# A change to a kernel

A Trainium2 kernel in raw Bass. Each change is traced through the code before it is run; then its result is given, and at the end why.

## The inputs

From the reference program:

~~~python
kernel_name = 'mk_adaln_attn_ffn_d1_seqx_r8_0cfcb1'
~~~

The reference program's inputs, by name, type and shape:

~~~text
x: float32 [8, 128, 128]
cond_1024: float32 [8, 128]
L0_cond_Wx: float32 [128, 128]
L0_cond_Wh: float32 [128, 128]
L0_cond_b: float32 [128]
L0_attn_latent_w: float32 [128, 36]
L0_attn_latent_b: float32 [36]
L0_attn_Wd_w: float32 [16, 128, 36]
L0_attn_Wd_b: float32 [16, 36]
L0_attn_out_w: float32 [576, 128]
L0_attn_out_b: float32 [128]
L0_cond2_conv_b: float32 [128]
L0_cond2_Wp: float32 [128, 128]
L0_cond2_bp: float32 [128]
L0_cond2_Ws: float32 [128, 64]
L0_cond2_bs: float32 [64]
L0_cond2_A_log: float32 [64]
L0_cond2_dt_log: float32 [64]
L0_cond2_Wo: float32 [64, 128]
L0_cond2_bo: float32 [128]
L0_ffn_Wqkv: float32 [6, 128, 3072]
L0_ffn_q_scale: float32 [6, 64]
L0_ffn_k_scale: float32 [6, 64]
L0_ffn_Wo: float32 [6, 1024, 128]
L0_ffn_ln_g: float32 [6, 128]
L0_ffn_ln_b: float32 [6, 128]
L0_ffn_W1: float32 [6, 128, 682]
L0_ffn_b1: float32 [6, 682]
L0_ffn_W2: float32 [6, 341, 128]
L0_ffn_b2: float32 [6, 128]
~~~

## The kernel

This version passes the check below. Parts that the changes do not touch are left out, as marked.

~~~python
from contextlib import ExitStack
import concourse.bass as bass
import numpy as np
from concourse import mybir
ALU = mybir.AluOpType
ACT = mybir.ActivationFunctionType
AX_X = mybir.AxisListType.X
F32 = mybir.dt.float32
BF16 = mybir.dt.bfloat16
F32R = mybir.dt.float32r
I32 = mybir.dt.int32
P = 128
NB = 8
T = 128
D = 128
MASKED = -1e30
AH, AL = 16, 36
ODD = 64
SN = 64
DEPTH, FH, FD, WIN = 6, 16, 64, 32
INNER = FH * FD
FI = 341
FI_CUTS = [(0, 128), (128, 256), (256, FI)]
HALF = FD // 2
UNITS = DEPTH * NB
PV_CUTS = [(0, 6), (6, 11), (11, 16)]
BANK = 512
TANH_CLAMP = 7.99881172180175781
TANH_SMALL = 0.0004
TANH_N = (-2.76076847742355e-16, 2.00018790482477e-13, -8.60467152213735e-11, 5.12229709037114e-08,
          1.48572235717979e-05, 6.37261928875436e-04, 4.89352455891786e-03)
TANH_Q = (1.19825839466702e-06, 1.18534705686654e-04, 2.26843463243900e-03, 4.89352518554385e-03)
# ... lines 33 to 39 stand in the diff
    inv_freq = (1.0 / 10000.0 ** (half / FD)).astype(np.float32)
    t = np.arange(T, dtype=np.float32)
    freqs = t[:, None] * inv_freq[None, :]
    base = ((half + 0.4 * FD) / (1.4 * FD)).astype(np.float32)
    power = (t - T // 2) / np.float32(WIN // 2)
    scale = (base[None, :] ** power[:, None]).astype(np.float32)
    cos, sin = np.cos(freqs), np.sin(freqs)
    rot = [np.concatenate(a, 1) for a in (
        (cos * scale, cos * scale), (sin * scale, -sin * scale),
        (cos / scale, cos / scale), (sin / scale, -sin / scale))]
    i, j = np.arange(T)[:, None], np.arange(T)[None, :]
    causal = np.where(i >= j, 0.0, MASKED)
    window = np.where((i < j) | (i > j + WIN), MASKED, 0.0)
    shift = (j == i + 1).astype(np.float32)
# ... lines 54 to 59 stand in the diff
def heads_of(tile, n, d=FD):
    return tile.rearrange("p (h d) -> p h d", d=d)
def program(nc, A, out):
    ctx = ExitStack()
    with ctx:
        def sb(name, shape, dt=F32):
            return ctx.enter_context(nc.sbuf_tensor(name, shape, dt))
        def sem(name):
# ... lines 68 to 73 stand in the diff
        masks = sb("masks", [P, 2, BANK], BF16)
        rope = sb("rope", [P, 4, FD])
        x_tok = sb("x_tok", [P, NB, D])
        wx = sb("wx", [D, D])
        wh = sb("wh", [D, D])
        rnn_b = sb("rnn_b", [D, 1])
        ones_row = sb("ones_row", [P, D])
# ... lines 81 to 106 left out
        hT = sb("hT", [D, T + 1, NB])
        xT = sb("xT", [D, T + 1, NB])
        X1 = sb("X1", [P, NB, D])
        X = sb("X", [P, NB, D])
# ... lines 111 to 117 left out
        qT = sb("qT", [P, 8, T])
        kT = sb("kT", [P, 8, T])
# ... lines 120 to 156 left out
        hgT = sb("hgT", [P, 3, T])
        o_fin = sb("o_fin", [P, NB, D])
        w_part = sb("w_part", [P, 2, 2, D], F32R)
        h_now = sb("h_now", [P, NB])
# ... lines 161 to 166 stand in the diff
        f_now = sb("f_now", [P, 2 * NB])
        f_part = sb("f_part", [P, 2 * NB, 2])
        z_sq = sb("z_sq", [P, 2 * NB])
        z_neg = sb("z_neg", [P, 2 * NB])
        z_part = sb("z_part", [P, 2 * NB, 2])
        f_term = sb("f_term", [P, 2 * NB, 5])
        f_tmp = sb("f_tmp", [P, 8, 2 * NB])
        q_term = sb("q_term", [P, NB, 5])
# ... lines 175 to 180 stand in the diff
        adds = [[qkv_w[:, n, 1536 * m:1536 * m + 1536].rearrange("p (n i c) -> p n i c", n=NB, c=3)
                 for m in range(2)] for n in range(2)]
        trace = o_w[:].rearrange("p a k c -> p (a k c)")[:, 0:1536].rearrange("p (n i) -> p n i", n=NB)
        in_x = sem("in_x")
# ... lines 185 to 190 left out
        pool_up = sem("pool_up")
        ones_ready = sem("ones_ready")
        xT_pe = sem("xT_pe")
        xT_sb = sem("xT_sb")
# ... lines 195 to 198 left out
        rnn_const = sem("rnn_const")
        w_split = sem("w_split")
        rnn_op = sem("rnn_op")
        h_ready = sem("h_ready")
        split_done = [sem("split_h"), sem("split_x")]
# ... lines 204 to 210 stand in the diff
        rest_placed = [sem("rest_placed_h"), sem("rest_placed_x")]
        sum_placed = [sem("sum_placed_h"), sem("sum_placed_x")]
        a_q = sem("a_q")
        a_qT = sem("a_qT")
# ... lines 215 to 298 left out
        def value(eng, x):
            return x if isinstance(x, int) else eng.snap(x)
        def place(eng, unit):
            return value(eng, unit % NB), value(eng, unit // NB), value(eng, (unit // NB) % 2)
        def one(tile, n):
            return tile[:, n] if isinstance(n, int) else tile[:, bass.ds(n, 1)].rearrange(
                "p a n -> p (a n)")
        def column(name):
            return A[name].rearrange("(p a) -> p a", a=1)
        def over_rows(ap, n):
            return ap.rearrange("(a n) -> a n", a=1).to_broadcast([P, n])
        @block.sync
        def _(sp):
# ... lines 312 to 317 stand in the diff
            sp.dma_start(masks32[:], A["masks"]).then_inc(in_const, 16)
            sp.dma_start(shift[:], A["shift"]).then_inc(in_const, 16)
            sp.dma_start(rope[:], A["rope"]).then_inc(in_const, 16)
            for n, name in enumerate(("L0_ffn_q_scale", "L0_ffn_k_scale")):
                sp.dma_start(qk_scale[:, n].rearrange("p l d -> p (l d)"),
                             over_rows(A[name].rearrange("l d -> (l d)"), DEPTH * FD)).then_inc(in_const, 16)
            sp.dma_start(wp[:], A["L0_cond2_Wp"]).then_inc(in_const, 16)
            sp.dma_start(conv_b[:], column("L0_cond2_conv_b")).then_inc(in_const, 16)
            sp.dma_start(bp[:], column("L0_cond2_bp")).then_inc(in_const, 16)
            sp.wait_ge(pool_up, 1)
            for at in (0, ODD):
                sp.dma_start(latw[:, at:at + AL], A["L0_attn_latent_w"]).then_inc(in_att, 16)
                sp.dma_start(latb[at:at + AL, :], column("L0_attn_latent_b")).then_inc(in_att, 16)
                sp.dma_start(wd[:, :, at:at + AL],
                             A["L0_attn_Wd_w"].rearrange("(j o) c l -> o c j l", o=2)[at // ODD]).then_inc(in_att, 16)
                sp.dma_start(wdb[at:at + AL, :], A["L0_attn_Wd_b"].rearrange("(j o) l -> o l j", o=2)[at // ODD],
                             allow_slow_non_contiguous=True).then_inc(in_att, 16)
            sp.dma_start(outw[:, 0:4, :], A["L0_attn_out_w"][0:512, :].rearrange("(k p) c -> p k c", p=P)).then_inc(
                in_att, 16)
            sp.dma_start(outw[0:64, 4, :], A["L0_attn_out_w"][512:576, :]).then_inc(in_att, 16)
            sp.dma_start(outb[:], over_rows(A["L0_attn_out_b"], D)).then_inc(in_att, 16)
            sp.dma_start(ws[:], A["L0_cond2_Ws"]).then_inc(in_gate, 16)
            sp.dma_start(bs[:], column("L0_cond2_bs")).then_inc(in_gate, 16)
            sp.dma_start(wo2[:], A["L0_cond2_Wo"]).then_inc(in_gate, 16)
            sp.dma_start(bo2[:], over_rows(A["L0_cond2_bo"], D)).then_inc(in_gate, 16)
            sp.dma_start(gate_z[:, NB * T:NB * T + 1], column("L0_cond2_A_log")).then_inc(in_gate, 16)
            sp.dma_start(gate_z[:, NB * T + 1:NB * T + 2], column("L0_cond2_dt_log")).then_inc(in_gate, 16)
            for src, dst in (("L0_ffn_ln_g", ln_g), ("L0_ffn_ln_b", ln_b)):
                sp.dma_start(dst[:], A[src].rearrange("l c -> c l"), allow_slow_non_contiguous=True).then_inc(in_gate, 16)
            def load_layer(layer, half):
                def row(name):
                    return A[name][bass.ds(layer, 1)]
                for dst, src in (
# ... lines 351 to 353 left out
                    (b1[:, half], row("L0_ffn_b1").to_broadcast([P, 2 * FI])),
                    (w2[:, half, 0:2], row("L0_ffn_W2")[:, 0:256].rearrange("a (k p) c -> p (a k) c", p=P)),
                    (w2[0:FI - 256, half, 2], row("L0_ffn_W2")[:, 256:FI].rearrange("a p c -> p (a c)")),
                    (b2[:, half], row("L0_ffn_b2").to_broadcast([P, D])),
                ):
# ... lines 359 to 365 stand in the diff
            for layer in range(2, DEPTH):
                sp.wait_ge(in_w, LAYER_LOADS * layer)
                sp.wait_ge(x_ready, NB * layer)
                load_layer(layer, layer % 2)
            sp.wait_ge(fin_ready, 1)
            sp.dma_start(out.rearrange("b t c -> t b c"), o_fin[:]).then_inc(stored, 16)
            sp.wait_ge(stored, 16)
        @block.gpsimd
        def _(pool):
# ... lines 375 to 377 left out
            pool.memset(offset[:, 1:2], OFFSET).then_inc(rnn_const, 1)
            pool.wait_ge(rnn_const, 1)
            for r, c in enumerate(TANH_N):
                pool.memset(coef[:, r, 0:NB], c)
            for r, c in enumerate(TANH_Q):
                pool.memset(coef[:, r + len(TANH_N) - len(TANH_Q), NB:2 * NB], c)
            for n in range(2):
                pool.memset(guess[n][:, :, 0:1], OFFSET)
            pool.memset(f_tmp[:], 0.0).then_inc(rnn_const, 1)
            pool.memset(wd[:], 0.0)
            pool.memset(latw[:], 0.0)
            pool.memset(wdb[:], 0.0)
            pool.memset(latb[:], 0.0)
# ... lines 391 to 397 stand in the diff
            pool.memset(eps[:], 1e-5)
            pool.memset(x1T[:], 0.0)
            pool.memset(xsT[:], 0.0)
            pool.memset(decay[:], 1.0).then_inc(pool_up, 1)
            pool.wait_ge(pool_up, 2)
            pool.memset(decay[:, :, 0:1], 0.0)
            for layer in range(DEPTH):
                for n in range(2):
                    pool.tensor_tensor(rope_l[:, layer, 2 * n:2 * n + 2, :], rope[:, 2 * n:2 * n + 2, :],
                                       qk_scale[:, n, layer, :].unsqueeze(1).to_broadcast([P, 2, FD]), ALU.mult)
# ... lines 408 to 442 stand in the diff
                               ALU.add).then_inc(pool_up, 1)
            def keep(i, par, new, mid, old, ahead):
                if mid:
# ... lines 446 to 448 left out
            def slot(i, par, new, score, mid, old, ahead):
                def link(ins, semaphore, count):
                    ins.then_inc(semaphore, 1)
                    pool.wait_ge(semaphore, count)
                i = value(pool, i)
                def chunk(c):
# ... lines 455 to 457 left out
                    o, c_, s_ = (r.rearrange("p (h s d) -> p h s d", s=2, d=HALF)
                                 for r in (qk[:, c, :], rot_c[:, c % 2, :], rot_s[:, c % 2, :]))
                    pool.tensor_tensor(o, c_, s_[:, :, ::-1, :], ALU.add).then_inc(rot_sum, 1)
                    heads_summed = value(pool, four + (c + 1))
                    pool.wait_ge(pool_up, 1)
# ... lines 463 to 467 left out
                    pool.tensor_tensor(heads_of(qk[:, c, :], 8), heads_of(qk[:, c, :], 8),
                                       rs[:, c, :].unsqueeze(2).to_broadcast([P, 8, FD]),
                                       ALU.mult).then_inc(qk_ready, 1)
                def norm():
# ... lines 472 to 475 left out
                    pool.tensor_tensor(xmb[:, par, :], xm[:, par, :], one(b2, half), ALU.add).then_inc(xmb_ready, 1)
# ... lines 477 to 484 left out
        @block.scalar
        def _(act):
            act.wait_ge(xT_pe, 2)
# ... lines 488 to 510 stand in the diff
                two = value(act, 2 * i)
                def exp(n, sub):
                    act.wait_ge(a_sub, sub)
                    act.activation(prob[:, 1024 * n:1024 * n + 1024], prob[:, 1024 * n:1024 * n + 1024], ACT.Exp,
                                   scale=float(D // AH) ** -0.5).then_inc(a_exp, 1)
# ... lines 516 to 518 left out
                if new:
                    act.wait_ge(a_kv, i + 1)
                    act.activation(kvT[:, par, :], bank[0:ODD + AL, 7, 0:T], ACT.Identity, bias=latb[:],
                                   scale=1.0).then_inc(a_kvT, 1)
# ... lines 523 to 538 left out
                if old:
# ... lines 540 to 543 left out
                    act.activation(one(gate_c, b), bank[SN:2 * SN, 0, 0:T], ACT.Tanh, bias=bpc[SN:2 * SN, :],
                                   scale=1.0).then_inc(g_pre, 1)
                if mid:
                    act.wait_ge(a_zT, two - 1)
                    act.copy(attT[:, 0:3, :], heads_of(bank[:, 4, 0:3 * T], 3, T)).then_inc(a_zTe, 1)
                    act.wait_ge(a_zT, two)
# ... lines 550 to 557 left out
            act.activation(gate_e[:], gate_e[:], ACT.Exp, scale=-1.0).then_inc(g_a, 1)
            act.wait_ge(g_a, 2)
            act.activation(gate_e[:], gate_e[:], ACT.Ln, bias=1.0).then_inc(g_a, 1)
# ... lines 561 to 567 left out
            def slot(i, par, new, score, mid, old, ahead):
                i = value(act, i)
                four = value(act, 4 * i)
                two = value(act, 2 * i)
# ... lines 572 to 581 left out
                def exp(n, sub):
                    act.wait_ge(s_sub, sub)
                    act.activation(prob[:, 1024 * n:1024 * n + 1024], prob[:, 1024 * n:1024 * n + 1024], ACT.Exp,
                                   scale=8.0).then_inc(s_exp, 1)
# ... lines 586 to 588 left out
                def turned(c):
                    act.wait_ge(qkT_ready, four + (c - 3))
                    dst = (qT, kT)[c % 2]
# ... lines 592 to 600 left out
                if old:
                    layer = place(act, i - 3)[1]
                    act.wait_ge(xnT_ready, i - 2)
                    act.activation(xnT[:], bank[:, 6, 0:T], ACT.Identity, scale=ln_g[:, bass.ds(layer, 1)],
                                   bias=ln_b[:, bass.ds(layer, 1)]).then_inc(xnT_copied, 1)
# ... lines 606 to 621 left out
                act.wait_ge(warm_ready, two + 1)
# ... lines 623 to 630 left out
                if mid:
                    for c in (0, 1):
                        act.wait_ge(attT_ready, two + (c - 3))
# ... lines 634 to 642 left out
                act.wait_ge(warm_ready, two + 2)
# ... lines 644 to 646 left out
            act.copy(warm[:], eye[:, 0:2]).then_inc(warm_ready, 1)
# ... lines 648 to 650 left out
        def _(dve):
            dve.memset(ones_row[:], 1.0).then_inc(ones_ready, 1)
            dve.wait_ge(xT_pe, 1)
# ... lines 654 to 660 stand in the diff
                count[0] += 1
                ins.then_inc(rnn_op, 1)
                return count[0]
            def after(n):
                dve.wait_ge(rnn_op, n)
            def upper(dst, src):
                return step(dve.tensor_scalar(dst.bitcast(I32), src.bitcast(I32), UPPER, None, ALU.bitwise_and))
            def tt(dst, a, b, op):
# ... lines 669 to 737 stand in the diff
                                                    op1=ALU.max))
                after(n_x)
                twice = xc.unsqueeze(1).to_broadcast([P, 2, NB])
                n_z = tt(z_sq[:].rearrange("p (a n) -> p a n", a=2), twice, twice, ALU.mult)
                after(n_m)
                step(dve.tensor_scalar(big, mag, TANH_SMALL, None, ALU.is_ge))
                n_l = step(dve.tensor_scalar(low, mag, TANH_SMALL, None, ALU.is_lt))
                after(n_z)
                n_u = upper(z_part[:, :, 0], z_sq[:])
                step(dve.tensor_scalar(z_neg[:], z_sq[:], -1.0, None, ALU.mult))
                after(n_u)
                n_v = tt(z_part[:, :, 1], z_sq[:], z_part[:, :, 0], ALU.subtract)
                after(n_l)
# ... lines 751 to 757 stand in the diff
                after(tt(q_term[:, :, 0], xc, f_now[:, 0:NB], ALU.mult))
                n_nq = step(dve.scalar_tensor_tensor(out=nq, in0=q_term[:, :, 0], scalar=-1.0, in1=rc, op0=ALU.mult,
                                                     op1=ALU.mult))
                n_q0 = tt(q0, q_term[:, :, 0], rc, ALU.mult)
                n_dl = tt(q_part[:, :, 1], den, q_part[:, :, 0], ALU.subtract)
                after(n_nq)
                n_h = upper(f_part[:, 0:NB, 0], nq)
                after(n_h)
                n_h = tt(f_part[:, 0:NB, 1], nq, f_part[:, 0:NB, 0], ALU.subtract)
                after(n_h)
                n_t = tt(q_term[:, :, 1:5].rearrange("p n (a b) -> p n a b", b=2),
                         f_part[:, 0:NB].unsqueeze(3).to_broadcast([P, NB, 2, 2]),
                         q_part[:].unsqueeze(2).to_broadcast([P, NB, 2, 2]), ALU.mult)
                after(n_t)
                n_t = step(dve.tensor_reduce(res, q_term[:], AX_X, ALU.add))
                after(n_t)
                n_t = tt(mag, res, rc, ALU.mult)
                after(n_t)
                n_t = tt(q, q0, mag, ALU.add)
# ... lines 777 to 785 stand in the diff
                after(upper(w_upper, w[:]))
                dve.tensor_copy(w_part[:, n, 0], w_upper)
# ... lines 788 to 816 stand in the diff
                dve.wait_ge(ready, count + 1)
                dve.tensor_reduce(mx[:, n, :], scores, AX_X, ALU.max).then_inc(done_max, 1)
                dve.wait_ge(done_max, count + 1)
                dve.tensor_tensor(prob[:, 1024 * n:1024 * n + 1024].rearrange("p (h t) -> p h t", t=T), scores,
                                  mx[:, n, :].unsqueeze(2).to_broadcast([P, 8, T]), ALU.subtract).then_inc(done_sub, 1)
            def latent(i, par, new, mid, old, ahead):
                i = value(dve, i)
                if new:
                    for c in (0, 1):
                        dve.wait_ge(a_q, 2 * i + (c + 1))
                        dve.tensor_tensor(qT[0:ODD + AL, 4 * c:4 * c + 4, :], heads_of(bank[0:ODD + AL, c, :], 4, T),
                                          wdb[:, 4 * c:4 * c + 4].unsqueeze(2).to_broadcast([ODD + AL, 4, T]),
                                          ALU.add).then_inc(a_qT, 1)
                    maxima(0, a_s, a_mx, a_sub, 2 * i)
                if mid:
                    for c in (0, 1):
# ... lines 833 to 837 left out
                        dve.tensor_tensor(att[:, 8 * c * AL:8 * (c + 1) * AL].rearrange("p (h d) -> p h d", d=AL),
                                          y[:, :, 0:AL], rd.unsqueeze(2).to_broadcast([P, 8, AL]),
                                          ALU.mult).then_inc(a_norm, 1)
                if new:
                    maxima(1, a_s, a_mx, a_sub, 2 * i + 1)
                if mid:
# ... lines 844 to 847 left out
                    dve.tensor_tensor(x1s[:, 1 - par, :], bank[:, 6, 0:D], one(x_tok, j), ALU.add).then_inc(a_x1, 1)
            dve.wait_ge(in_att, IN_ATT)
            dve.wait_ge(pool_up, 3)
            slots(dve, NB, 3, latent)
            last = [0]
            def link(ins):
                last[0] += 1
                ins.then_inc(g_v, 1)
                dve.wait_ge(g_v, last[0])
# ... lines 857 to 871 left out
            for c in (0, 1):
                dve.wait_ge(g_out, c + 1)
                dve.tensor_tensor(X[:, 4 * c:4 * c + 4, :], heads_of(bank[:, c, :], 4, D),
                                  bo2[:].unsqueeze(1).to_broadcast([P, 4, D]), ALU.add).then_inc(x_ready, NB // 2)
            def slot(i, par, new, score, mid, old, ahead):
# ... lines 877 to 881 left out
                def rotate(c):
# ... lines 883 to 886 left out
                    for n, dst in ((0, rot_c), (1, rot_s)):
                        table = rope_l[:, bass.ds(layer, 1), 2 * (c % 2) + n, :]
                        ins = dve.tensor_tensor(heads_of(dst[:, c % 2, :], 8), head, table.to_broadcast([P, 8, FD]),
# ... lines 890 to 892 left out
                def normalise(c):
# ... lines 894 to 900 left out
                    dve.tensor_tensor(heads_of(att[:, a * FD:b * FD], b - a), o[:, :, 0:FD],
                                      rd.unsqueeze(2).to_broadcast([P, b - a, FD]), ALU.mult).then_inc(att_ready, 1)
# ... lines 903 to 917 left out
                if old:
                    batch_k, _, half_k = place(dve, i - 3)
                    bias = one(b1, half_k)
                    count = value(dve, 2 * i - 5)
                    dve.wait_ge(hg_ready, count)
                    dve.tensor_tensor(gate_in[:], bank[:, 7, 0:FI], bias[:, FI:2 * FI], ALU.add).then_inc(gate_ready, 1)
                    dve.wait_ge(hg_ready, count + 1)
                    dve.tensor_tensor(val[:], bank[:, 6, 0:FI], bias[:, 0:FI], ALU.add).then_inc(val_ready, 1)
                if old:
                    dve.wait_ge(val_ready, i - 2)
                    dve.wait_ge(gelu_ready, i - 2)
                    dve.tensor_tensor(hg[:], val[:], gate_g[:], ALU.mult).then_inc(mul_ready, 1)
                if mid:
                    mine = xm[:, par, :]
                    dve.wait_ge(o_ready, i - 1)
                    dve.tensor_tensor(mine, bank[:, 6, 0:D], one(X, place(dve, i - 2)[0]), ALU.add).then_inc(xm_ready, 1)
# ... lines 934 to 940 left out
                if old:
                    dve.wait_ge(y_ready, i - 2)
                    dve.wait_ge(xmb_ready, i - 2)
                    dve.tensor_tensor(one(X, batch_k), bank[:, 7, 0:D], xmb[:, 1 - par, :], ALU.add).then_inc(x_ready, 1)
                if mid:
                    dve.wait_ge(rstd_ready, i - 1)
                    dve.tensor_scalar(xn[:, 0:64], mine[:, 0:64], mv[:, 0:1], rstd[:, 1:2], ALU.subtract, ALU.mult)
                    dve.tensor_scalar(xn[:, 64:128], bank[:, 6, 0:64], mv[:, 0:1], rstd[:, 1:2], ALU.subtract,
                                      ALU.mult).then_inc(xn_ready, 1)
            slots(dve, UNITS, 4, slot)
            dve.wait_ge(a_kept, NB)
            dve.wait_ge(x_ready, NB + UNITS)
# ... lines 953 to 959 stand in the diff
                ins.then_inc(xT_pe, 1)
            pe.transpose(bank[:, 2, 0:NB], cond[:], eye[0:NB, 0:NB]).then_inc(cond_pe, 1)
            pe.wait_ge(in_const, IN_CONST)
            pe.matmul(bank[:, 3, 0:1], wp[:], conv_b[:], start=True, stop=True).then_inc(bp_pe, 1)
            def times(bnk, n, w, d, half, start, stop):
# ... lines 965 to 980 stand in the diff
                    times(at, n, 0, 1, half, False, False)
                    times(at, n, 1, 0, half, False, False)
                    times(at, n, 1, 1, half, False, True).then_inc(rest_ready[n], 1)
            pe.wait_ge(w_split, 2)
# ... lines 985 to 1005 stand in the diff
                ins.then_inc(done, 1)
            def prob_block(h):
                return 1024 * (h // 8) + 512 * (h % 2) + P * (h % 8 // 2)
            def probs_transposed(c, done):
                for m in range(4):
                    at = prob_block(4 * c + m)
                    ins = pe.transpose(bank[:, 4 + c % 2, m * T:(m + 1) * T], prob[:, at:at + P], eye[:])
                ins.then_inc(done, 1)
# ... lines 1014 to 1016 left out
            def scores(n, q, k, width, done):
                for m in range(4):
                    for odd in (0, 1):
                        rows = slice(64 * odd, 64 * odd + width)
                        ins = pe.matmul(bank[:, 2 + odd, m * T:(m + 1) * T], q[rows, 4 * n + m, :], k(rows, 4 * n + m),
                                        start=False, stop=True, skip_group_check=True)
                ins.then_inc(done, 1)
            def latent(i, par, new, mid, old, ahead):
# ... lines 1025 to 1027 left out
                two = value(pe, 2 * i)
                def probs(c):
                    pe.wait_ge(a_exp, two + (c // 2 - 1))
                    if c >= 2:
                        pe.wait_ge(a_pTe, four + (c - 5))
                    elif old:
                        pe.wait_ge(a_zTe, two + (c - 3))
                    probs_transposed(c, a_pT)
                def all_scores(n):
                    if n == 1 or mid:
                        pe.wait_ge(a_sub, two + n)
                    mask(0)
                    pe.wait_ge(a_qT, two + (n + 1))
                    scores(n, qT, lambda rows, m: kvT[rows, par, :], AL, a_s)
                if new:
# ... lines 1043 to 1046 left out
                    for c in (0, 1):
                        if mid:
                            pe.wait_ge(a_qT, two + (c - 1))
                        if c == 0 and later:
                            pe.wait_ge(g_pre, i - 2)
                        for m in range(4):
                            ins = pe.matmul(bank[0:ODD + AL, c, m * T:(m + 1) * T], wd[:, 4 * c + m, :], hb,
                                            start=True, stop=True)
                        ins.then_inc(a_q, 1)
                    pe.wait_ge(a_kvT, i + 1)
                    pe.transpose(bank[:, 7, T:T + ODD + AL], kvT[:, par, :], eye[0:ODD + AL, 0:ODD + AL]).then_inc(
# ... lines 1058 to 1071 left out
                if mid:
# ... lines 1073 to 1076 left out
                    for c in (0, 1):
                        for h in range(8):
                            ins = pe.matmul(bank[:, 6 + c, h * (AL + 1):(h + 1) * (AL + 1)], probT[:, 8 * c + h, :],
# ... lines 1080 to 1097 left out
                if mid:
                    pe.wait_ge(a_zTe, two)
                    for m in range(5):
                        rows = slice(0, P if m < 4 else 64)
                        ins = pe.matmul(bank[:, 6, 0:D], attT[rows, m, :], outw[rows, m, :], start=(m == 0), stop=(m == 4))
# ... lines 1103 to 1111 left out
            for half in range(2):
                for b in range(4):
                    ins = pe.matmul(bank[:, half, b * D:(b + 1) * D], gate_c[:, 4 * half + b, :], wo2[:],
# ... lines 1115 to 1119 left out
            def slot(i, par, new, score, mid, old, ahead):
                first = isinstance(i, int) and i <= 3
                i = value(pe, i)
                four = value(pe, 4 * i)
                two = value(pe, 2 * i)
# ... lines 1125 to 1129 left out
                def project(c):
                    at = (0, INNER, BANK, INNER + BANK, 2 * INNER, 2 * INNER + BANK)[c]
# ... lines 1132 to 1163 left out
                def values(c):
# ... lines 1165 to 1174 left out
                    for h in range(a, b):
                        ins = pe.matmul(bank[:, 6 + c % 2, (h - a) * (FD + 1):(h - a + 1) * (FD + 1)],
# ... lines 1177 to 1191 left out
                def attention_out():
# ... lines 1193 to 1196 left out
                    for m in range(8):
                        ins = pe.matmul(bank[:, 6, 0:D], attT[:, m, :], wo_j[:, :, m, :].rearrange("p a n -> p (a n)"),
                                        start=(m == 0), stop=(m == 7))
                    ins.then_inc(o_ready, 1)
                def turn_hidden():
                    pe.wait_ge(mul_ready, i - 2)
                    for m, (a, b) in enumerate(FI_CUTS):
                        ins = pe.transpose(bank[0:b - a, 7, m * T:(m + 1) * T], hg[:, a:b], eye[:])
                    ins.then_inc(hgT_ready, 1)
                def narrow():
                    pe.wait_ge(hgT_copied, i - 2)
                    for m, (a, b) in enumerate(FI_CUTS):
                        ins = pe.matmul(bank[:, 7, 0:D], hgT[0:b - a, m, :],
# ... lines 1210 to 1293 left out
~~~

## The check

Each version is built for the chip and then run in the instruction-level simulator with its race detector on. The run must end, and the outputs must be finite and agree with the reference within bounds. A version can fail by a data race, a semaphore race, a deadlock, NaN or inf, wrong values, a read of memory that it has not written, or a refusal by the build. The simulator fills memory that was never written with NaN and refuses most reads of bytes that still belong to an earlier tile.

## Change 1, to the kernel above

~~~diff
--- before.py
+++ after.py
@@ -33,7 +33,9 @@
 TANH_ROUNDS = len(TANH_N) - 1
 ORDERED_ROUNDS = 4
 UPPER = -4096
-OFFSET = 24.0
+X_DIFF = (1, 2)
+X_SCAN = {4: (0, 2), 5: (2, 4), 6: (4, 8)}
+OFFSET = 12.0
 PAIRS = 64
 def constants():
     half = np.arange(0, FD, 2, dtype=np.float32)
@@ -54,6 +56,7 @@
     return {
         "rope": np.stack(rot, 1).astype(np.float32),
         "eye": np.eye(P, dtype=np.float32),
+        "upto": (i <= j).astype(np.float32),
         "shift": shift,
         "masks": np.stack([np.tile(causal, (1, 4)), np.tile(window, (1, 4))], 1).astype(np.float32),
     }
@@ -68,6 +71,7 @@
             return ctx.enter_context(nc.semaphore(name))
         bank = ctx.enter_context(nc.psum_tensor("bank", [P, 8, BANK], F32))
         eye = sb("eye", [P, P])
+        upto = sb("upto", [P, P])
         eye16 = sb("eye16", [P, P], BF16)
         shift = sb("shift", [P, P])
         masks32 = sb("masks32", [P, 2, BANK])
@@ -161,6 +165,7 @@
         part = sb("part", [P, 2, 2, NB])
         xw = sb("xw", [P, NB])
         sum_m = sb("sum_m", [P, NB])
+        sum_x = sb("sum_x", [P, NB])
         pre = sb("pre", [P, NB])
         offset = sb("offset", [P, 2])
         coef = sb("coef", [P, 1 + TANH_ROUNDS, 2 * NB])
@@ -175,6 +180,7 @@
         q_part = sb("q_part", [P, NB, 2])
         q_tmp = sb("q_tmp", [P, 10, NB])
         diag = [tile[:] for tile in diag_tiles]
+        tri = [tile[:] for tile in (qT, kT)]
         guess = [tile[:, 0:NB * (D + 1)].rearrange("p (n k) -> p n k", k=D + 1)
                  for tile in (w1[:].rearrange("p a n -> p (a n)"), b1[:].rearrange("p a n -> p (a n)"))]
         diff = [qk[:, 2 * n:2 * n + 2, :].rearrange("p a (n k) -> p (a n) k", k=D) for n in range(2)]
@@ -204,7 +210,9 @@
         diag_upper = [sem("diag_upper_h"), sem("diag_upper_x")]
         diag_lower = [sem("diag_lower_h"), sem("diag_lower_x")]
         diag_half = sem("diag_half_h")
-        term_ready = [sem("term_h"), sem("term_x")]
+        tri_ready = [sem("tri_h"), sem("tri_x")]
+        sum_ready = [sem("sum_h"), sem("sum_x")]
+        h_static = sem("h_static")
         guessed = [sem("guessed_h"), sem("guessed_x")]
         diff_ready = [sem("diff_h"), sem("diff_x")]
         rest_ready = [sem("rest_h"), sem("rest_x")]
@@ -312,6 +320,7 @@
             sp.dma_start(x_tok[:], A["x"].rearrange("b t c -> t b c")).then_inc(in_x, 16)
             sp.dma_start(eye[:], A["eye"]).then_inc(in_x, 16)
             sp.dma_start(cond[:], A["cond_1024"]).then_inc(in_x, 16)
+            sp.dma_start(upto[:], A["upto"]).then_inc(in_x, 16)
             sp.dma_start(wx[:], A["L0_cond_Wx"]).then_inc(in_rnn, 16)
             sp.dma_start(wh[:], A["L0_cond_Wh"]).then_inc(in_rnn, 16)
             sp.dma_start(rnn_b[:], column("L0_cond_b")).then_inc(in_rnn, 16)
@@ -359,7 +368,7 @@
                     sp.dma_start(dst, src).then_inc(in_w, 16)
             sp.wait_ge(h_ready, T + 1)
             sp.wait_ge(rest_placed[1], 2 * T + 2)
-            sp.wait_ge(sum_placed[1], T + 1)
+            sp.wait_ge(sum_placed[1], 2 * T + 2)
             load_layer(0, 0)
             sp.wait_ge(in_w, LAYER_LOADS)
             load_layer(1, 1)
@@ -391,7 +400,7 @@
             pool.memset(kv_aug[:], 1.0).then_inc(pool_up, 1)
             pool.wait_ge(in_const, IN_CONST)
             pool.tensor_copy(masks[:], masks32[:])
-            pool.wait_ge(in_x, 48)
+            pool.wait_ge(in_x, 64)
             pool.tensor_copy(eye16[:], eye[:])
             pool.memset(v_aug[:], 1.0)
             pool.memset(halfs[:], -0.5)
@@ -408,35 +417,39 @@
             pool.wait_ge(cond_ready, 1)
             for k in range(NB):
                 pool.tensor_scalar(conv_w[:, k, :], wp[:], condT[:, k:k + 1], None, ALU.mult)
-            def lower(n, a, b):
-                return pool.tensor_tensor(diag[n][:, 1, a:b, :], eye[:].unsqueeze(1).to_broadcast([P, b - a, D]),
-                                          part[:, n, 1, a:b].unsqueeze(2).to_broadcast([P, b - a, D]), ALU.mult)
-            def place_sums(n):
-                for m, (dst, odd, sign) in enumerate((((1, 0), 0, 1.0), ((0, 1), 0, -1.0), ((0, 2), 1, 1.0),
-                                                      ((1, 2), 1, -1.0))):
-                    src = guess[n][:, :, 1:].rearrange("p n (i c) -> p n i c", c=2)[:, :, :, odd]
-                    ins = pool.tensor_scalar(adds[n][dst[0]][:, :, :, dst[1]], src, sign, -sign * OFFSET,
-                                             ALU.mult, ALU.add)
-                ins.then_inc(sum_placed[n], 1)
-            pool.wait_ge(split_done[1], 1)
-            lower(1, 0, NB).then_inc(diag_lower[1], 1)
-            pool.wait_ge(guessed[1], 1)
-            place_sums(1)
+            def triangle(n, src):
+                for half in range(2):
+                    rows = slice(4 * half, 4 * half + 4)
+                    pool.tensor_tensor(tri[n][:, rows, :], upto[:].unsqueeze(1).to_broadcast([P, 4, D]),
+                                       src[:, rows].unsqueeze(2).to_broadcast([P, 4, D]), ALU.mult).then_inc(
+                        tri_ready[n], 1)
+            def place_sums(n, counts):
+                for half in range(2):
+                    rows = slice(4 * half, 4 * half + 4)
+                    first, second = (guess[n][:, rows, 1:].rearrange("p n (i c) -> p n i c", c=2)[:, :, :, odd]
+                                     for odd in range(2))
+                    pool.wait_ge(guessed[n], counts[half])
+                    pool.tensor_tensor(adds[n][1][:, rows, :, 0], first,
+                                       offset[:, 0:1].unsqueeze(2).to_broadcast([P, 4, PAIRS]), ALU.add)
+                    pool.tensor_scalar(adds[n][0][:, rows, :, 1], first, -1.0, OFFSET, ALU.mult, ALU.add)
+                    pool.tensor_scalar(adds[n][0][:, rows, :, 2], second, 1.0, -OFFSET, ALU.mult, ALU.add)
+                    ins = pool.tensor_scalar(adds[n][1][:, rows, :, 2], second, -1.0, OFFSET, ALU.mult, ALU.add)
+                    ins.then_inc(sum_placed[n], 1)
+            def at_step(m):
+                return xT[:, bass.ds(m, 1), :].rearrange("p a n -> p (a n)")
+            pool.wait_ge(in_x, 64)
+            pool.wait_ge(xT_sb, 2)
+            triangle(1, xT[:, 0, :])
+            place_sums(1, (1, 2))
             with pool.Fori(0, T) as t:
-                done = value(pool, t + 1)
-                ahead_ = value(pool, t + 2)
-                pool.wait_ge(split_done[0], done)
-                lower(0, 0, NB // 2).then_inc(diag_lower[0], 1)
-                pool.wait_ge(split_done[1], ahead_)
-                lower(1, 0, NB).then_inc(diag_lower[1], 1)
-                parts_used = value(pool, t + 1)
-                pool.wait_ge(pool_up, 1)
-                pool.wait_ge(guessed[0], parts_used)
-                place_sums(0)
-                next_used = value(pool, t + 2)
-                pool.wait_ge(pool_up, 1)
-                pool.wait_ge(guessed[1], next_used)
-                place_sums(1)
+                this, two = value(pool, t + 1), value(pool, 2 * t)
+                counts = [value(pool, two + n) for n in (1, 2, 3, 4)]
+                pool.wait_ge(h_static, this)
+                triangle(0, h_now[:])
+                pool.wait_ge(guessed[1], counts[1])
+                triangle(1, at_step(this))
+                place_sums(0, counts[0:2])
+                place_sums(1, counts[2:4])
             pool.wait_ge(in_att, IN_ATT)
             pool.wait_ge(xT_pe, 2)
             pool.tensor_tensor(x_tok[:], x_tok[:], outb[:].unsqueeze(1).to_broadcast([P, NB, D]),
@@ -488,23 +501,40 @@
             act.copy(xT[:, 0:T, 4:8].rearrange("c t b -> c b t"), heads_of(bank[:, 1, :], 4, T)).then_inc(xT_sb, 1)
             act.wait_ge(bp_pe, 1)
             act.activation(bpc[:], bank[:, 3, 0:1], ACT.Identity, bias=bp[:], scale=1.0).then_inc(bpc_ready, 1)
-            def place_rests(n, count):
+            def lower(n, a, b):
+                for m in range(a, b):
+                    ins = act.activation(diag[n][:, 1, m, :], eye[:], ACT.Copy, scale=part[:, n, 1, m:m + 1])
+                ins.then_inc(diag_lower[n], 1)
+            def take_sums(n, counts):
                 for half in range(2):
-                    act.wait_ge(rest_ready[n], count + (half + 1))
+                    act.wait_ge(sum_ready[n], counts[half])
+                    act.activation(guess[n][:, 4 * half:4 * half + 4, 1:],
+                                   bank[:, 4 * n + half, :].rearrange("p (n k) -> p n k", k=D), ACT.Identity,
+                                   bias=offset[:, 1:2], scale=1.0).then_inc(guessed[n], 1)
+            def place_rests(n, counts):
+                for half in range(2):
+                    act.wait_ge(rest_ready[n], counts[half])
                     src = bank[:, 4 * n + 2 + half, :].rearrange("p (n i c) -> p n i c", n=4, c=2)
                     rows = slice(4 * half, 4 * half + 4)
                     act.copy(adds[n][0][:, rows, :, 0], src[:, :, :, 0])
                     act.copy(adds[n][1][:, rows, :, 1], src[:, :, :, 1]).then_inc(rest_placed[n], 1)
-            act.wait_ge(in_x, 48)
-            place_rests(1, 0)
+            act.wait_ge(in_x, 64)
+            act.wait_ge(rnn_const, 2)
+            act.wait_ge(split_done[1], 1)
+            lower(1, 0, NB)
+            take_sums(1, (1, 2))
+            place_rests(1, (1, 2))
             with act.Fori(0, T) as t:
                 two = value(act, 2 * t)
+                counts = [value(act, two + n) for n in (1, 2, 3, 4)]
                 act.wait_ge(split_done[0], value(act, t + 1))
-                for n in range(NB // 2, NB):
-                    ins = act.activation(diag[0][:, 1, n, :], eye[:], ACT.Copy, scale=part[:, 0, 1, n:n + 1])
-                ins.then_inc(diag_half, 1)
-                place_rests(0, two)
-                place_rests(1, value(act, 2 * t + 2))
+                lower(0, 0, NB // 2)
+                take_sums(0, counts[0:2])
+                place_rests(0, counts[0:2])
+                act.wait_ge(split_done[1], value(act, t + 2))
+                lower(1, 0, NB)
+                take_sums(1, counts[2:4])
+                place_rests(1, counts[2:4])
             def latent(i, par, new, mid, old, ahead):
                 i = value(act, i)
                 four = value(act, 4 * i)
@@ -654,7 +684,7 @@
             dve.tensor_copy(xT[:, 0:T, 0:4].rearrange("c t b -> c b t"), heads_of(bank[:, 0, :], 4, T)).then_inc(xT_sb, 1)
             dve.wait_ge(cond_pe, 1)
             dve.tensor_copy(condT[:], bank[:, 2, 0:NB]).then_inc(cond_ready, 1)
-            dve.tensor_copy(h_now[:], bank[:, 2, 0:NB])
+            dve.tensor_copy(h_now[:], bank[:, 2, 0:NB]).then_inc(h_static, 1)
             dve.tensor_copy(hT[:, 0, :], bank[:, 2, 0:NB]).then_inc(h_ready, 1)
             count = [0]
             def step(ins):
@@ -669,69 +699,67 @@
                 return step(dve.tensor_tensor(dst, a, b, op))
             def split(n, src):
                 after(upper(part[:, n, 0, :], src))
-                ins = dve.tensor_tensor(part[:, n, 1, :], src, part[:, n, 0, :], ALU.subtract)
-                ins.then_inc(split_done[n], 1)
+                dve.tensor_tensor(part[:, n, 1, :], src, part[:, n, 0, :], ALU.subtract).then_inc(split_done[n], 1)
                 dve.tensor_tensor(diag[n][:, 0], eye[:].unsqueeze(1).to_broadcast([P, NB, D]),
                                   part[:, n, 0, :].unsqueeze(2).to_broadcast([P, NB, D]), ALU.mult).then_inc(
                     diag_upper[n], 1)
-            def first_scan(n, ready):
-                for half in range(2):
-                    dve.wait_ge(term_ready[n], ready + (half + 1))
-                    for b in range(4):
-                        ins = dve.tensor_tensor_scan(guess[n][:, 4 * half + b, 1:], ones_row[:],
-                                                     bank[:, 4 * n + half, b * D:(b + 1) * D], OFFSET, ALU.mult, ALU.add)
-                ins.then_inc(guessed[n], 1)
-                dve.wait_ge(guessed[n], value(dve, ready // 2 + 1) if isinstance(ready, int) else first_count[n])
-                dve.tensor_tensor(diff[n], guess[n][:, :, 0:D], guess[n][:, :, 1:], ALU.subtract).then_inc(
-                    diff_ready[n], 1)
-            def second_scan(n, dst, rests, sums):
-                dve.wait_ge(rest_placed[n], rests)
-                dve.wait_ge(sum_placed[n], sums)
-                for b in range(NB):
-                    last = step(dve.tensor_tensor_scan(
-                        trace[:, b, :], adds[n][0][:, b].rearrange("p i c -> p (i c)"),
-                        adds[n][1][:, b].rearrange("p i c -> p (i c)"), 0.0, ALU.add, ALU.add))
-                after(last)
+            def difference(n, half, halves):
+                rows = slice(4 * half, 4 * half + 4)
+                dve.wait_ge(guessed[n], halves)
+                dve.tensor_tensor(diff[n][:, rows, :], guess[n][:, rows, 0:D], guess[n][:, rows, 1:],
+                                  ALU.subtract).then_inc(diff_ready[n], 1)
+            def scan(n, a, b):
+                for m in range(a, b):
+                    step(dve.tensor_tensor_scan(
+                        trace[:, m, :], adds[n][0][:, m].rearrange("p i c -> p (i c)"),
+                        adds[n][1][:, m].rearrange("p i c -> p (i c)"), 0.0, ALU.add, ALU.add))
+            def placed(n, halves):
+                dve.wait_ge(rest_placed[n], halves)
+                dve.wait_ge(sum_placed[n], halves)
+            def total(n, dst):
+                after(count[0])
                 return step(dve.scalar_tensor_tensor(out=dst, in0=guess[n][:, :, D], scalar=-OFFSET,
                                                      in1=trace[:, :, 3 * PAIRS - 1], op0=ALU.add, op1=ALU.add))
-            def fused(r, now):
-                p, s_, b_, a_, db, da, rr, e = (f_tmp[:, n, :] for n in range(8))
+            def with_bias():
+                after(total(1, sum_x[:]))
+                return step(dve.tensor_scalar(xw[:], sum_x[:], rnn_b[:], None, ALU.add))
+            def fused(r, now, between):
+                np_, s_, b_, a_, da, db, rr, e = (f_tmp[:, n, :] for n in range(8))
                 c = coef[:, r, :]
+                n_p = tt(f_term[:, :, 0], now, z_neg[:], ALU.mult)
                 n_hi = upper(f_part[:, :, 0], now)
-                n_p = tt(p, now, z_sq[:], ALU.mult)
-                n_0 = tt(f_term[:, :, 0], now, z_neg[:], ALU.mult)
+                after(n_p)
+                n_s = tt(s_, c, f_term[:, :, 0], ALU.subtract)
                 after(n_hi)
                 n_lo = tt(f_part[:, :, 1], now, f_part[:, :, 0], ALU.subtract)
-                after(n_p)
-                n_s = tt(s_, p, c, ALU.add)
+                after(n_s)
+                if r <= ORDERED_ROUNDS:
+                    n_b = tt(b_, s_, c, ALU.subtract)
+                else:
+                    n_b = tt(b_, s_, f_term[:, :, 0], ALU.add)
                 after(n_lo)
                 n_t = tt(f_term[:, :, 1:5].rearrange("p n (a b) -> p n a b", b=2),
                          f_part[:].unsqueeze(3).to_broadcast([P, 2 * NB, 2, 2]),
                          z_part[:].unsqueeze(2).to_broadcast([P, 2 * NB, 2, 2]), ALU.mult)
-                after(n_s)
+                after(n_b)
                 if r <= ORDERED_ROUNDS:
-                    n_b = tt(b_, s_, c, ALU.subtract)
-                    after(max(n_t, n_0))
-                    n_e = step(dve.tensor_reduce(e, f_term[:], AX_X, ALU.add))
-                    after(n_b)
-                    n_r = tt(rr, p, b_, ALU.subtract)
+                    tt(rr, b_, f_term[:, :, 0], ALU.add)
                 else:
-                    n_b = tt(b_, s_, p, ALU.subtract)
-                    after(max(n_t, n_0))
-                    n_e = step(dve.tensor_reduce(e, f_term[:], AX_X, ALU.add))
-                    after(n_b)
                     n_a = tt(a_, s_, b_, ALU.subtract)
-                    n_db = tt(db, c, b_, ALU.subtract)
+                    tt(db, b_, c, ALU.subtract)
+                after(n_t)
+                n_e = step(dve.tensor_reduce(e, f_term[:], AX_X, ALU.add))
+                if r > ORDERED_ROUNDS:
                     after(n_a)
-                    n_da = tt(da, p, a_, ALU.subtract)
+                    n_da = tt(da, f_term[:, :, 0], a_, ALU.add)
                     after(n_da)
-                    n_r = tt(rr, da, db, ALU.add)
-                after(n_r)
-                n_r = tt(p, rr, e, ALU.add)
-                after(n_r)
-                n_f = tt(f_now[:], s_, p, ALU.add)
-                after(n_f)
-            def tanh():
+                    n_e = tt(rr, da, db, ALU.add)
+                if between is not None:
+                    between(r)
+                after(n_e)
+                after(tt(np_, e, rr, ALU.subtract))
+                after(tt(f_now[:], s_, np_, ALU.add))
+            def tanh(between):
                 xc, mag, big, small_x, rc, q0, nq, res, q, low = (q_tmp[:, n, :] for n in range(10))
                 n_x = step(dve.tensor_scalar(xc, pre[:], TANH_CLAMP, -TANH_CLAMP, ALU.min, ALU.max))
                 n_m = step(dve.scalar_tensor_tensor(out=mag, in0=pre[:], scalar=-1.0, in1=pre[:], op0=ALU.mult,
@@ -751,7 +779,7 @@
                 tt(small_x, low, pre[:], ALU.mult)
                 after(n_v)
                 for r in range(1, TANH_ROUNDS + 1):
-                    fused(r, coef[:, 0, :] if r == 1 else f_now[:])
+                    fused(r, coef[:, 0, :] if r == 1 else f_now[:], between)
                 den = f_now[:, NB:2 * NB]
                 n_rc = step(dve.reciprocal(rc, den))
                 upper(q_part[:, :, 0], den)
@@ -777,9 +805,9 @@
                 after(n_t)
                 n_t = tt(nq, q, big, ALU.mult)
                 after(n_t)
-                return tt(h_now[:], nq, small_x, ALU.add)
+                dve.tensor_tensor(h_now[:], nq, small_x, ALU.add).then_inc(h_static, 1)
             dve.wait_ge(rnn_const, 2)
-            dve.wait_ge(in_x, 48)
+            dve.wait_ge(in_x, 64)
             dve.wait_ge(in_rnn, 48)
             for n, w in enumerate((wh, wx)):
                 w_upper = diff[n][:, 0, :]
@@ -788,29 +816,46 @@
                 dve.tensor_tensor(w_part[:, n, 1], w[:], w_upper, ALU.subtract).then_inc(w_split, 1)
             dve.wait_ge(xT_sb, 2)
             split(1, xT[:, 0, :])
-            first_scan(1, 0)
-            after(count[0])
+            for half in range(2):
+                difference(1, half, half + 1)
+            placed(1, 2)
+            scan(1, 0, NB)
+            after(with_bias())
             dve.sem_clear(rnn_op)
             def at_step(m):
                 return xT[:, bass.ds(m, 1), :].rearrange("p a n -> p (a n)")
-            first_count = [None, None]
             with dve.Fori(0, T) as t:
                 count[0] = 0
-                this, two, following = value(dve, t + 1), value(dve, 2 * t), value(dve, t + 2)
-                first_count[0], first_count[1] = this, following
+                this, two = value(dve, t + 1), value(dve, 2 * t)
+                counts = [value(dve, two + n) for n in (1, 2, 3, 4)]
+                dve.wait_ge(h_static, this)
                 split(0, h_now[:])
-                dve.wait_ge(rest_ready[1], value(dve, 2 * t + 2))
+                dve.wait_ge(split_done[0], this)
+                dve.tensor_tensor(diag[0][:, 1, NB // 2:NB, :], eye[:].unsqueeze(1).to_broadcast([P, NB // 2, D]),
+                                  part[:, 0, 1, NB // 2:NB].unsqueeze(2).to_broadcast([P, NB // 2, D]),
+                                  ALU.mult).then_inc(diag_half, 1)
                 split(1, at_step(this))
-                after(second_scan(1, sum_m[:], value(dve, 2 * t + 2), this))
-                n_xw = step(dve.tensor_scalar(xw[:], sum_m[:], rnn_b[:], None, ALU.add))
-                after(n_xw)
-                first_scan(0, two)
-                first_scan(1, value(dve, 2 * t + 2))
-                after(second_scan(0, sum_m[:], value(dve, 2 * t + 2), this))
+                for half in range(2):
+                    difference(0, half, counts[half])
+                for half in range(2):
+                    placed(0, counts[half])
+                    scan(0, 4 * half, 4 * half + 4)
+                after(total(0, sum_m[:]))
                 after(tt(pre[:], xw[:], sum_m[:], ALU.add))
-                last = tanh()
-                after(last)
+                def of_x(r):
+                    if r in X_DIFF:
+                        half = X_DIFF.index(r)
+                        difference(1, half, counts[2 + half])
+                    if r in X_SCAN:
+                        a, b = X_SCAN[r]
+                        for half in range(2):
+                            if a == 4 * half:
+                                placed(1, counts[2 + half])
+                        scan(1, a, b)
+                tanh(of_x)
+                after(with_bias())
                 dve.sem_clear(rnn_op)
+                dve.wait_ge(h_static, value(dve, t + 2))
                 dve.tensor_copy(hT[:, bass.ds(this, 1), :].rearrange("p a n -> p (a n)"), h_now[:]).then_inc(h_ready, 1)
             def maxima(n, ready, done_max, done_sub, count):
                 scores = bank[:, 2:4, :].rearrange("p a (h t) -> p (a h) t", t=T)
@@ -953,7 +998,7 @@
             dve.tensor_tensor(o_fin[:], X[:], X1[:], ALU.add).then_inc(fin_ready, 1)
         @block.tensor
         def _(pe):
-            pe.wait_ge(in_x, 48)
+            pe.wait_ge(in_x, 64)
             for half in range(2):
                 for b in range(4):
                     ins = pe.transpose(bank[:, half, b * T:(b + 1) * T], x_tok[:, 4 * half + b, :], eye[:])
@@ -965,16 +1010,16 @@
                 return pe.matmul(bank[:, bnk, :], w_part[:, n, w],
                                  diag[n][:, d, 4 * half:4 * half + 4, :].rearrange("p n k -> p (n k)"),
                                  start=start, stop=stop)
-            def terms(n):
+            def sums(n):
+                w = (wh, wx)[n]
                 for half in range(2):
-                    at = 4 * n + half
-                    times(at, n, 1, 0, half, True, False)
-                    times(at, n, 0, 1, half, False, False)
-                    times(at, n, 0, 0, half, False, True).then_inc(term_ready[n], 1)
-            def rests(n, count):
-                pe.wait_ge(diff_ready[n], count)
+                    pe.wait_ge(tri_ready[n], now[n][half])
+                    pe.matmul(bank[:, 4 * n + half, :], w[:], tri[n][:, 4 * half:4 * half + 4, :].rearrange("p n k -> p (n k)"),
+                              start=True, stop=True).then_inc(sum_ready[n], 1)
+            def rests(n):
                 for half in range(2):
                     at = 4 * n + 2 + half
+                    pe.wait_ge(diff_ready[n], now[n][half])
                     pe.matmul(bank[:, at, :], eye[:], diff[n][:, 4 * half:4 * half + 4, :].rearrange("p n k -> p (n k)"),
                               start=True, stop=False)
                     times(at, n, 0, 0, half, False, False)
@@ -985,21 +1030,24 @@
             pe.wait_ge(xT_sb, 2)
             pe.wait_ge(h_ready, 1)
             pe.wait_ge(bpc_ready, 1)
+            now = [None, (1, 2)]
+            sums(1)
             pe.wait_ge(diag_upper[1], 1)
             pe.wait_ge(diag_lower[1], 1)
-            terms(1)
-            rests(1, 1)
+            rests(1)
             with pe.Fori(0, T) as t:
-                this, following = value(pe, t + 1), value(pe, t + 2)
+                this, following, two = value(pe, t + 1), value(pe, t + 2), value(pe, 2 * t)
+                counts = [value(pe, two + n) for n in (1, 2, 3, 4)]
+                now = [counts[0:2], counts[2:4]]
+                sums(0)
                 pe.wait_ge(diag_upper[0], this)
                 pe.wait_ge(diag_lower[0], this)
                 pe.wait_ge(diag_half, this)
-                terms(0)
+                rests(0)
+                sums(1)
                 pe.wait_ge(diag_upper[1], following)
                 pe.wait_ge(diag_lower[1], following)
-                terms(1)
-                rests(0, this)
-                rests(1, following)
+                rests(1)
             def transposed(dst, src, cols, n, done):
                 for m in range(n):
                     ins = pe.transpose(dst[:, m * T:(m + 1) * T], src[:, cols + m * P:cols + (m + 1) * P], eye[:])
~~~

### Trace

1. Hunks in order.
   - Constants: `OFFSET` 24 to 12; `X_DIFF`, `X_SCAN` added.
   - `upto` added as constant, tile (512 B a partition) and fourth `in_x` DMA; `sum_x` is 32 B.
   - `tri` aliases `qT`, `kT`.
   - Semaphores: `term_ready` out; `tri_ready`, `sum_ready`, `h_static` in.
   - SP waits `sum_placed[1]` for 2T+2.
   - Pool: `triangle`, and `place_sums` by halves.
   - ACT: `lower`, `take_sums`, `place_rests`.
   - DVE: `difference`, `scan`, `placed`, `total`, new signs in `fused`, X work between tanh rounds.
   - PE: `sums` writes banks 4n, 4n+1; `rests` writes 4n+2, 4n+3.

2. `in_x`: four DMAs give 64, and every printed wait now says 64. `upto` is read only by Pool, after `pool.wait_ge(in_x, 64)`. Left-out lines may hold further waits or the binding of `A["upto"]`; nothing printed contradicts them. The total SBUF space cannot be formed; growth is 544 B.

3. Meaning of the triangle. `upto[p,k]` is 1 for p <= k, so `w` times `tri` gives in column k the sum of products 0..k. `take_sums` puts it in `guess[..., 1:]` plus OFFSET, and column 0 holds OFFSET from the memset. That is what the removed scan produced. Shapes: [P,4,128] gives 512 columns, one bank. The operands `wx`/`wh` and `qT`/`kT` are all F32; no mix with F32R.

4. Does the guess need the scan's exact rounding? `diff` holds g[k]-g[k+1], and the rest group adds the exact term to it, so an error of the guess goes into the rests and returns through the scan. With 12 and sums below 4 in size, the grid is 2^-20 and the differences are exact; outside that binade they are still multiples of a fine grid. The four `place_sums` writes keep destinations and signs: (1,0) first-OFFSET, (0,1) its negative, (0,2) second-OFFSET, (1,2) its negative. The first uses `offset[:, 0:1]`, whose memset is left out; the printed OFFSET in column 1, followed by `pool.wait_ge(rnn_const, 1)`, is all that shows. Its broadcast, [P,1,1] to [P,4,64], is legal.

5. Counts. Before the loop, system 1 gets 2 each on `tri_ready`, `sum_ready`, `guessed`, `diff_ready`, `rest_ready`, `rest_placed`, `sum_placed`. Trip t adds two per system: system 0 reaches 2t+1, 2t+2, system 1 reaches 2t+3, 2t+4. Those are `counts`. Trip 0 gives 1,2 and 3,4; trip 64 gives 129,130 and 131,132; trip 127 gives 255,256 and 257,258. SP's 2T+2 is 258. `h_static` is 1 at first, t+2 after trip t. `diag_lower[1]` is 1, then t+2, matching `following`; `diag_half` and `diag_lower[0]` are t+1. PE's `now` is rebound in the same function, so the closures read the new lists.

6. Progress in trip 0. DVE passes `h_static` 1 and issues both splits with no PE wait. Pool forms triangle 0, needs `guessed[1]` >= 2 (before the loop), forms triangle 1. PE does `sums(0)`, ACT takes them, DVE makes differences, PE `rests(0)`, then `sums(1)`; ACT places rests 0, then needs `split_done[1]` >= 2, already issued. Tanh rounds 1 and 2 wait for `guessed[1]` 3 and 4; rounds 4 and 6 wait for placed halves 3 and 4. ACT's and PE's parts in these need of tanh only the `difference(1, ...)` of rounds 1 and 2, which come before rounds 4 and 6. No cycle. `X_SCAN` covers rows 0-2, 2-4, 4-8, and round 6 exists, as `TANH_ROUNDS` is 6.

7. PSUM reuse. Banks 0,1: `sums(0)` waits for `tri_ready[0]`, which follows `h_static`, which follows DVE's wait on `guessed[0]` 2t of the previous trip, so ACT has read. Banks 4,5: could PE overwrite them while ACT reads? `pool.wait_ge(guessed[1], counts[1])`, 2t+2, precedes triangle 1 and closes it. Banks 2,3 and 6,7 wait for `diff_ready`, behind DVE's `placed` of the preceding trip. At trip 0, bank 3 is covered by `bpc_ready`, bank 2 by `h_ready`, banks 0,1 by `xT_sb`. Collision on a bank is the hazard the Trainium skill's PSUM page describes; ACT reading bank 0 while PE writes bank 1 is not one.

8. `part[1]` and `diag[1]`: the removed `dve.wait_ge(rest_ready[1], ...)` guarded `split(1)`. The replacement is `placed(1, ...)` before the loop (2) and in rounds 4, 6: `rest_placed[1]` follows ACT's `rest_ready` wait, hence PE's reads and its `diag_lower` wait. System 0 is covered by `placed(0, ...)`.

9. `adds[1]` at trip 0: `h_static` is 1 from the initial copy, so it proves nothing about the scan before the loop. Can Pool overwrite what that scan reads? Pool's `place_sums(1, ...)` waits `guessed[1]` >= 3; ACT gives that only after `split_done[1]` >= 2, which DVE issues after `after(with_bias())`. Closed. ACT's `guess[1]` and rest writes pass the same wait. `adds[0]` was read before the previous `h_static`. `guess[0]` is covered by `split_done[0]`, after `total(0)` and Pool's `sum_placed[0]`.

10. `h_now`: Pool reads it in both halves of triangle 0; DVE overwrites after both `guessed[0]` halves. `tri[0]` and `tri[1]` are rewritten only after Pool's `guessed` waits, which imply PE finished. Later writers of `qT`, `kT` follow the ends of these chains. At trip 127, Pool reads `xT[:, 128]`, as the old `split(1)` did; its writer is left out.

11. DVE read-after-write. The Vector page of the Trainium skill says the DRAIN does not protect a same-engine read, so waits are needed. `split_done[0]` >= this guards `part` before the lower diag half. `total` begins with `after(count[0])`, covering all scans; `with_bias` waits for `sum_x`, and `xw` is waited before `sem_clear`. The last `h_now` write is outside `rnn_op`; `h_static` t+2 guards its copy. `sem_clear` comes after the highest count, so no increment is pending.

12. `fused`: f_term0 = -p; s = c+p. Up to round 4, b = s-c, rr = b-p, the old rr negated. Later b = s-p, a = s-b, db = b-c, da = a-p, rr their sum, again negated. Then `e - rr` equals the old sum. Waits: b after n_s; a and db after n_b; rr after n_da, whose count also covers db; in early rounds `after(n_e)` covers the earlier rr. `z_neg` precedes n_v, which is waited for.

13. `trace` is shared: `total(0)` is awaited before `scan(1)` in round 4, and `total(1)` before the next trip. SP overwrites `b1`, `o_w` and `qkv_w` only after `h_ready` T+1, whose copy follows `with_bias`.

14. No fault found. The riskiest new access is the trip 0 reuse of `adds[1]`, closed by `act.wait_ge(split_done[1], value(act, t + 2))`; next the `sums(1)` banks, closed by Pool's `guessed[1]` wait. What remains is space and left-out lines. The version is expected to pass.

Verdict before the run: it passes the check (chance of passing: 85 in 100).

### Result

The version passed the check.

## Why change 1 passed

A near version failed with a data race:

~~~text
RaceCondition: Single-core race (core 0)
READ(part) without proper synchronization with prior op WRITE(part) which is DVE instruction #28, but this READ is only synchronized with DVE instructions through #27.
Prior Instruction I-1758 : DVE TensorTensor wait:S[rnn_op]>=1 out=[dt.float32@part_set+8:[[32, 128], [1, 8]]] in=[dt.float32@h_now_set:[[8, 128], [1, 8]], dt.float32@part_set:[[32, 128], [1, 8]]] op=AluOpType.subtract  update:S[split_h]++1
[cut]
~~~

From that version to this one:

~~~diff
--- before.py
+++ after.py
@@ -427,10 +427,12 @@
                 for half in range(2):
                     rows = slice(4 * half, 4 * half + 4)
-                    pool.wait_ge(pool_up, 1)
+                    first, second = (guess[n][:, rows, 1:].rearrange("p n (i c) -> p n i c", c=2)[:, :, :, odd]
+                                     for odd in range(2))
                     pool.wait_ge(guessed[n], counts[half])
-                    for side, place_, odd, sign in ((1, 0, 0, 1.0), (0, 1, 0, -1.0), (0, 2, 1, 1.0), (1, 2, 1, -1.0)):
-                        src = guess[n][:, rows, 1:].rearrange("p n (i c) -> p n i c", c=2)[:, :, :, odd]
-                        ins = pool.tensor_scalar(adds[n][side][:, rows, :, place_], src, sign, -sign * OFFSET,
-                                                 ALU.mult, ALU.add)
+                    pool.tensor_tensor(adds[n][1][:, rows, :, 0], first,
+                                       offset[:, 0:1].unsqueeze(2).to_broadcast([P, 4, PAIRS]), ALU.add)
+                    pool.tensor_scalar(adds[n][0][:, rows, :, 1], first, -1.0, OFFSET, ALU.mult, ALU.add)
+                    pool.tensor_scalar(adds[n][0][:, rows, :, 2], second, 1.0, -OFFSET, ALU.mult, ALU.add)
+                    ins = pool.tensor_scalar(adds[n][1][:, rows, :, 2], second, -1.0, OFFSET, ALU.mult, ALU.add)
                     ins.then_inc(sum_placed[n], 1)
             def at_step(m):
@@ -829,4 +831,5 @@
                 dve.wait_ge(h_static, this)
                 split(0, h_now[:])
+                dve.wait_ge(split_done[0], this)
                 dve.tensor_tensor(diag[0][:, 1, NB // 2:NB, :], eye[:].unsqueeze(1).to_broadcast([P, NB // 2, D]),
                                   part[:, 0, 1, NB // 2:NB].unsqueeze(2).to_broadcast([P, NB // 2, D]),
@@ -851,8 +854,8 @@
                         scan(1, a, b)
                 tanh(of_x)
+                after(with_bias())
+                dve.sem_clear(rnn_op)
                 dve.wait_ge(h_static, value(dve, t + 2))
                 dve.tensor_copy(hT[:, bass.ds(this, 1), :].rearrange("p a n -> p (a n)"), h_now[:]).then_inc(h_ready, 1)
-                after(with_bias())
-                dve.sem_clear(rnn_op)
             def maxima(n, ready, done_max, done_sub, count):
                 scores = bank[:, 2:4, :].rearrange("p a (h t) -> p (a h) t", t=T)
~~~

The delicate place is the new DVE multiply that fills the upper half of `diag[0][:, 1]`. Before the change ACT built that half and Pool the other half, and each waited first on `split_done[0]`. Now DVE reads `part[:, 0, 1, NB // 2:NB]` shortly after writing it in `split(0, h_now[:])`. That write increments `split_done[0]`, not `rnn_op`, and no `after(...)` stands between it and this read. The line that closes it is `dve.wait_ge(split_done[0], this)`: the count is 0 before trip 0's write, and t+1 is met only once trip t's write is done.

The near version lacked that line. Its message names instruction #28, a DVE subtract writing `part_set+8` with update `split_h`, which is exactly the second write of `split(0, ...)`. The reader was synchronized only through #27. The text is cut, so the reader is likely the DVE multiply, as ACT's reader has its own wait.

The message fits the rule: a DVE read of what DVE wrote needs a wait or an explicit drain that covers its producer. The Vector page also says that the DRAIN does not make such a read safe. It adds that one intervening DVE op removed the stale read in its measured cases. The `diag_upper` multiply stands between here, so whether the near version would read stale data on a chip is not run.

The trace in hindsight. The forecast was right. Step 11 decided it: it names `split_done[0]` >= this as the guard of `part` before the lower diagonal half. Step 14 calls the trip 0 reuse of `adds[1]` the riskiest access; its closing chain holds, but the near run broke on `part`. Steps 2, 4 and 10 leaned on unprinted matter: the binding of `upto` and the space total, the value of `offset[:, 0:1]`, and the writer of `xT[:, 128]`. The pass settles that the build accepted the space and binding, and that these values serve in the simulator.

To carry over. When work moves onto the engine that produces its operand, check for a wait or an explicit drain that really covers that producing instruction, since a wait on a local step counter may not cover it.
